# DLRM tower: dense features for the first layer taken from their own PSUM transpose step; MIX bank rotation, body order and dense reload wait rearranged

A Trainium2 kernel in raw Bass, reviewed for correctness before it was run.

## The reference

~~~python
import numpy as np
import jax
import jax.numpy as jnp
def _softmax(x, axis=-1):
    return jax.nn.softmax(x, axis=axis)
def _gelu(x):
    return jax.nn.gelu(x, approximate=True)
def _silu(x):
    return jax.nn.silu(x)
def _sigmoid(x):
    return jax.nn.sigmoid(x)
def _layernorm(x, axis=-1, eps=1e-05):
    m = jnp.mean(x, axis=axis, keepdims=True)
    v = jnp.var(x, axis=axis, keepdims=True)
    return (x - m) / jnp.sqrt(v + eps)
def _scatter_add(tgt, idx, src, axis=0):
    return tgt.at[idx].add(src)
def _segment_sum(src, seg, n):
    return jax.ops.segment_sum(src, seg, n)
kernel_name = 'mk_dlrm_tower_d1_rec_r8_f79c23'
def setup_inputs(seed: int=0):
    np.random.seed(seed)
    _w = jnp.asarray
    def _rec_inputs():
        import jax
        import jax.numpy as jnp
        _tk = jax.random.key(seed)
        ids = jnp.stack([jax.random.randint(jax.random.fold_in(_tk, 200 + f), (2048,), 0, v, jnp.int32) for f, v in enumerate([1000, 12500, 1000, 125000, 1250, 1000, 12500, 12500, 1000, 1250, 1250, 1000, 1000, 1250, 12500, 1000, 12500, 1000, 12500, 12500, 1000, 1000, 1250, 1000, 1250, 1000])], axis=1)
        tbl_0 = 0.05 * jax.random.normal(jax.random.fold_in(_tk, 500 + 0), (1000, 128), jnp.float32)
        tbl_1 = 0.05 * jax.random.normal(jax.random.fold_in(_tk, 500 + 1), (12500, 128), jnp.float32)
        tbl_2 = 0.05 * jax.random.normal(jax.random.fold_in(_tk, 500 + 2), (1000, 128), jnp.float32)
        tbl_3 = 0.05 * jax.random.normal(jax.random.fold_in(_tk, 500 + 3), (125000, 128), jnp.float32)
        tbl_4 = 0.05 * jax.random.normal(jax.random.fold_in(_tk, 500 + 4), (1250, 128), jnp.float32)
        tbl_5 = 0.05 * jax.random.normal(jax.random.fold_in(_tk, 500 + 5), (1000, 128), jnp.float32)
        tbl_6 = 0.05 * jax.random.normal(jax.random.fold_in(_tk, 500 + 6), (12500, 128), jnp.float32)
        tbl_7 = 0.05 * jax.random.normal(jax.random.fold_in(_tk, 500 + 7), (12500, 128), jnp.float32)
        tbl_8 = 0.05 * jax.random.normal(jax.random.fold_in(_tk, 500 + 8), (1000, 128), jnp.float32)
        tbl_9 = 0.05 * jax.random.normal(jax.random.fold_in(_tk, 500 + 9), (1250, 128), jnp.float32)
        tbl_10 = 0.05 * jax.random.normal(jax.random.fold_in(_tk, 500 + 10), (1250, 128), jnp.float32)
        tbl_11 = 0.05 * jax.random.normal(jax.random.fold_in(_tk, 500 + 11), (1000, 128), jnp.float32)
        tbl_12 = 0.05 * jax.random.normal(jax.random.fold_in(_tk, 500 + 12), (1000, 128), jnp.float32)
        tbl_13 = 0.05 * jax.random.normal(jax.random.fold_in(_tk, 500 + 13), (1250, 128), jnp.float32)
        tbl_14 = 0.05 * jax.random.normal(jax.random.fold_in(_tk, 500 + 14), (12500, 128), jnp.float32)
        tbl_15 = 0.05 * jax.random.normal(jax.random.fold_in(_tk, 500 + 15), (1000, 128), jnp.float32)
        tbl_16 = 0.05 * jax.random.normal(jax.random.fold_in(_tk, 500 + 16), (12500, 128), jnp.float32)
        tbl_17 = 0.05 * jax.random.normal(jax.random.fold_in(_tk, 500 + 17), (1000, 128), jnp.float32)
        tbl_18 = 0.05 * jax.random.normal(jax.random.fold_in(_tk, 500 + 18), (12500, 128), jnp.float32)
        tbl_19 = 0.05 * jax.random.normal(jax.random.fold_in(_tk, 500 + 19), (12500, 128), jnp.float32)
        tbl_20 = 0.05 * jax.random.normal(jax.random.fold_in(_tk, 500 + 20), (1000, 128), jnp.float32)
        tbl_21 = 0.05 * jax.random.normal(jax.random.fold_in(_tk, 500 + 21), (1000, 128), jnp.float32)
        tbl_22 = 0.05 * jax.random.normal(jax.random.fold_in(_tk, 500 + 22), (1250, 128), jnp.float32)
        tbl_23 = 0.05 * jax.random.normal(jax.random.fold_in(_tk, 500 + 23), (1000, 128), jnp.float32)
        tbl_24 = 0.05 * jax.random.normal(jax.random.fold_in(_tk, 500 + 24), (1250, 128), jnp.float32)
        tbl_25 = 0.05 * jax.random.normal(jax.random.fold_in(_tk, 500 + 25), (1000, 128), jnp.float32)
        _rk = jax.random.fold_in(_tk, 7)
        r_dense_features = -0.000520686 + 1.00062 * jax.random.normal(jax.random.fold_in(_rk, 101), (2048, 128), jnp.float32)
        W_top1 = 0.0405887 * jax.random.normal(jax.random.fold_in(_tk, 801), (607, 512), jnp.float32)
        W_top2 = 0.0441942 * jax.random.normal(jax.random.fold_in(_tk, 802), (512, 256), jnp.float32)
        W_top3 = 0.0625 * jax.random.normal(jax.random.fold_in(_tk, 803), (256, 1), jnp.float32)
        b_top1 = jnp.zeros((512,), jnp.float32)
        b_top2 = jnp.zeros((256,), jnp.float32)
        return (r_dense_features, ids, tbl_0, tbl_1, tbl_2, tbl_3, tbl_4, tbl_5, tbl_6, tbl_7, tbl_8, tbl_9, tbl_10, tbl_11, tbl_12, tbl_13, tbl_14, tbl_15, tbl_16, tbl_17, tbl_18, tbl_19, tbl_20, tbl_21, tbl_22, tbl_23, tbl_24, tbl_25, W_top1, b_top1, W_top2, b_top2, W_top3)
    r_dense_features, ids, tbl_0, tbl_1, tbl_2, tbl_3, tbl_4, tbl_5, tbl_6, tbl_7, tbl_8, tbl_9, tbl_10, tbl_11, tbl_12, tbl_13, tbl_14, tbl_15, tbl_16, tbl_17, tbl_18, tbl_19, tbl_20, tbl_21, tbl_22, tbl_23, tbl_24, tbl_25, W_top1, b_top1, W_top2, b_top2, W_top3 = _rec_inputs()
    def _L0_rec_setup():
        import jax, jax.numpy as jnp
        import numpy as np
        NUM_SPARSE = 26
        EMBED_DIM = 128
        BATCH = 2048
        key = jax.random.key(seed)
        k1, k2 = jax.random.split(key)
        dense_features = jax.random.normal(k1, (BATCH, EMBED_DIM), dtype=jnp.float32)
        sparse_features = jax.random.normal(k2, (BATCH, NUM_SPARSE, EMBED_DIM), dtype=jnp.float32)
        return {'dense_features': dense_features, 'sparse_features': sparse_features}
    _L0_rec_all = _L0_rec_setup()
    _L0_rec_in = {k: v for k, v in _L0_rec_all.items() if k in ()}
    del _L0_rec_all
    return {'r_dense_features': r_dense_features, 'ids': ids, 'tbl_0': tbl_0, 'tbl_1': tbl_1, 'tbl_2': tbl_2, 'tbl_3': tbl_3, 'tbl_4': tbl_4, 'tbl_5': tbl_5, 'tbl_6': tbl_6, 'tbl_7': tbl_7, 'tbl_8': tbl_8, 'tbl_9': tbl_9, 'tbl_10': tbl_10, 'tbl_11': tbl_11, 'tbl_12': tbl_12, 'tbl_13': tbl_13, 'tbl_14': tbl_14, 'tbl_15': tbl_15, 'tbl_16': tbl_16, 'tbl_17': tbl_17, 'tbl_18': tbl_18, 'tbl_19': tbl_19, 'tbl_20': tbl_20, 'tbl_21': tbl_21, 'tbl_22': tbl_22, 'tbl_23': tbl_23, 'tbl_24': tbl_24, 'tbl_25': tbl_25, 'W_top1': W_top1, 'b_top1': b_top1, 'W_top2': W_top2, 'b_top2': b_top2, 'W_top3': W_top3}
def reference(r_dense_features, ids, tbl_0, tbl_1, tbl_2, tbl_3, tbl_4, tbl_5, tbl_6, tbl_7, tbl_8, tbl_9, tbl_10, tbl_11, tbl_12, tbl_13, tbl_14, tbl_15, tbl_16, tbl_17, tbl_18, tbl_19, tbl_20, tbl_21, tbl_22, tbl_23, tbl_24, tbl_25, W_top1, b_top1, W_top2, b_top2, W_top3):
    import jax
    import jax.numpy as jnp
    def _L0_rec_ref(dense_features, sparse_features):
        import jax, jax.numpy as jnp
        import numpy as np
        NUM_SPARSE = 26
        EMBED_DIM = 128
        BATCH = 2048
        F = NUM_SPARSE + 1
        combined = jnp.concatenate([dense_features[:, None, :], sparse_features], axis=1)
        interactions = jnp.einsum('bfd,bgd->bfg', combined, combined)
        iu, ju = jnp.triu_indices(F, k=1)
        interactions_flat = interactions[:, iu, ju]
        return jnp.concatenate([dense_features, interactions_flat], axis=1)
    e = jnp.stack([tbl_0[ids[:, 0]], tbl_1[ids[:, 1]], tbl_2[ids[:, 2]], tbl_3[ids[:, 3]], tbl_4[ids[:, 4]], tbl_5[ids[:, 5]], tbl_6[ids[:, 6]], tbl_7[ids[:, 7]], tbl_8[ids[:, 8]], tbl_9[ids[:, 9]], tbl_10[ids[:, 10]], tbl_11[ids[:, 11]], tbl_12[ids[:, 12]], tbl_13[ids[:, 13]], tbl_14[ids[:, 14]], tbl_15[ids[:, 15]], tbl_16[ids[:, 16]], tbl_17[ids[:, 17]], tbl_18[ids[:, 18]], tbl_19[ids[:, 19]], tbl_20[ids[:, 20]], tbl_21[ids[:, 21]], tbl_22[ids[:, 22]], tbl_23[ids[:, 23]], tbl_24[ids[:, 24]], tbl_25[ids[:, 25]]], axis=1)
    z = _L0_rec_ref(r_dense_features, e)
    z = z.reshape(z.shape[0], -1)
    h = jnp.concatenate([z, r_dense_features], axis=1)
    h = jnp.maximum(h @ W_top1 + b_top1, 0.0)
    h = jnp.maximum(h @ W_top2 + b_top2, 0.0)
    y = h @ W_top3
    return y
_drawn_inputs = setup_inputs
def setup_inputs(seed=0):
    import zlib
    import numpy as np
    out = dict(_drawn_inputs(seed))
    spreads = {'b_top1': (0.0, 0.1), 'b_top2': (0.0, 0.1)}
    factors = {}
    for name, (base, spread) in spreads.items():
        noise = np.random.default_rng([zlib.crc32(name.encode()), seed]).standard_normal(out[name].shape)
        drawn = base * np.exp(spread * noise) if base else spread * noise
        out[name] = jnp.asarray(drawn.astype(out[name].dtype))
    for name, factor in factors.items():
        out[name] = (out[name] * factor).astype(out[name].dtype)
    return out
~~~

## The kernel before

This version passed the check below.

~~~python
import numpy as np
import concourse.bass as bass
from concourse import mybir
from contextlib import ExitStack
BATCH, DIM, TABLES = 2048, 128, 26
VOCAB = [1000, 12500, 1000, 125000, 1250, 1000, 12500, 12500, 1000, 1250, 1250, 1000, 1000, 1250,
         12500, 1000, 12500, 1000, 12500, 12500, 1000, 1000, 1250, 1000, 1250, 1000]
FEATURES = TABLES + 1
PAIRS = FEATURES * (FEATURES - 1) // 2
HIDDEN1, HIDDEN2 = 512, 256
LOOKUPS = 9
LOOKED_UP = [t for t in range(TABLES) if VOCAB[t] == 1000][:LOOKUPS]
GATHERED = [t for t in range(TABLES) if t not in LOOKED_UP]
ORDER = [0] + [t + 1 for t in GATHERED] + [t + 1 for t in LOOKED_UP]
def pair_rows():
    rows = []
    for r in range(FEATURES):
        for s in range(r + 1, FEATURES):
            a, b = sorted((ORDER[r], ORDER[s]))
            rows.append(DIM + a * FEATURES - a * (a + 1) // 2 + (b - a - 1))
    return rows
def dlrm_tower(nc, dense, ids_gathered, ids_looked_up, tables, w1_dense, w1_pairs, b1, w2, b2, w3,
               out):
    fp32, fp32r = mybir.dt.float32, mybir.dt.float32r
    i32, u32 = mybir.dt.int32, mybir.dt.uint32
    ALU, ACT = mybir.AluOpType, mybir.ActivationFunctionType
    TILE, TILES = 128, 4
    BLOCK = TILE * TILES
    BLOCKS = BATCH // BLOCK
    NG = len(GATHERED)
    ROWED = NG + 1
    EMBED = [list(range(f, min(f + 4, ROWED))) for f in range(0, ROWED, 4)]
    bank_of = {f: e for e, features in enumerate(EMBED) for f in features}
    CHUNKS = 8
    TROWS = 1000 // CHUNKS
    SIDE = FEATURES - 1
    HALF = 16
    GRAMS = TILE // 4 // HALF * TILES
    KCH = [128, 128, PAIRS - 256, DIM]
    N1, N2 = HIDDEN1 // 128, HIDDEN2 // 128
    ONE_HOTS = 9
    assert LOOKUPS * CHUNKS % ONE_HOTS == 0
    EARLY = 2
    lookups = [("lookup", i, h) for i in range(LOOKUPS) for h in range(2)]
    early, halves = lookups[:2 * EARLY], lookups[2 * EARLY:]
    embeds = [("embed", t, e) for t in range(TILES - 2) for e in range(len(EMBED))]
    PARTS = ((3,), (0,), (1, 2))
    LAST = len(PARTS) - 1
    own = [[("layer1", 0, 0)], [("layer1", 1, 0)], [("z", 0), ("z", 1)], [("z", 2)],
           [("layer1", 0, 1)], [("layer1", 1, 1)], [("layer1", 0, 2)], [("layer1", 1, 2)],
           [("layer1", 2, p) for p in range(3)], [("layer1", 3, p) for p in range(3)], "E",
           [("layer2", 0)], [("layer2", 1)], "E", [("layer3",)], "E", "E", "E", "E", "E", "E"]
    TAIL = [("place", i) for i in range(EARLY)] + [("pair", 1)] + halves[:1]
    spaces = own.count("E")
    for k, steps in enumerate(own):
        if steps == "E":
            n = len(embeds) // spaces
            spaces, steps, embeds = spaces - 1, embeds[:n], embeds[n:]
        TAIL += steps
        upto = -(-(k + 1) * len(halves) // len(own))
        if "E" in own[k + 1:k + 2]:
            upto += upto % 2
        TAIL += [s for s in halves[:upto] if s not in TAIL]
    assert len(TAIL) == len(set(TAIL))
    tile2, tile3 = ([("embed", t, e) for e in range(len(EMBED))] for t in (2, 3))
    BODY = [("gram", 0), ("gram", 1), ("gram", 2), *tile2, ("gram", 3), ("gram", 4),
            *early, *tile3[:-1], ("gram", 5), tile3[-1], ("dense",), ("pair", 0),
            ("split", EARLY + 1), ("gram", 6), ("gram", 7)]
    EMB_USES = [s for s in TAIL + BODY if s[0] == "embed" or (s in halves and s[2] == 1)]
    MIX_USES = [("gram", n) for n in range(GRAMS)] + [s for s in TAIL if s[0] == "z"] + [("none",)]
    MLP_USES = [("place", i) for i in range(EARLY)] + [("layer1", n) for n in range(N1)] + \
        [("layer2", n) for n in range(N2)] + [("layer3",), ("none",)]
    assert len(MLP_USES) % 2 == 0
    assert len(EMB_USES) % 3 == 0 and len(MIX_USES) % 3 == 0
    PAIR_TILES = [slice(0, TILES // 2), slice(TILES // 2, TILES)]
    PAIR_ACT = 11
    first_pair = [r * SIDE - r * (r - 1) // 2 for r in range(SIDE)]
    ctx = ExitStack()
    with ctx:
        def sb(name, shape, dt=fp32):
            return ctx.enter_context(nc.sbuf_tensor(name, shape, dt))
        def sem(name):
            return ctx.enter_context(nc.semaphore(name))
        def banks(name, n):
            return [ctx.enter_context(nc.psum_tensor(f"{name}{i}", [128, 512], fp32)) for i in range(n)]
        emb = sb("emb", [128, BLOCK, FEATURES])
        shared_at = nc.sbuf_base
        shared = sb("shared", [128, 2 * N1 * BLOCK])
        gram = nc.alloc_sbuf_tensor_at("gram", [128, SIDE, 128], fp32, offset=shared_at)
        h1h = nc.alloc_sbuf_tensor_at("h1h", [128, N1, BLOCK], fp32r, offset=shared_at)
        h1l = nc.alloc_sbuf_tensor_at("h1l", [128, N1, BLOCK], fp32r, offset=shared_at + N1 * BLOCK * 4)
        rows = sb("rows", [128, TILES, NG, DIM])
        dense_rows = sb("dense_rows", [128, TILES, DIM])
        shared_z_at = nc.sbuf_base
        shared_z = sb("shared_z", [128, TILES * SIDE * 32])
        turned = nc.alloc_sbuf_tensor_at("turned", [128, TILES, SIDE, 32], u32, offset=shared_z_at)
        zh = nc.alloc_sbuf_tensor_at("zh", [128, 3, BLOCK], fp32r, offset=shared_z_at)
        zl = nc.alloc_sbuf_tensor_at("zl", [128, 3, BLOCK], fp32r, offset=shared_z_at + 3 * BLOCK * 4)
        dense_h = sb("dense_h", [128, BLOCK], fp32r)
        dense_l = sb("dense_l", [128, BLOCK], fp32r)
        pairs = sb("pairs", [128, 4, PAIRS])
        gather_ids = sb("gather_ids", [128, TILES, NG], i32)
        w1h = sb("w1h", [128, 4, HIDDEN1], fp32r)
        w1l = sb("w1l", [128, 4, HIDDEN1], fp32r)
        w2h = sb("w2h", [128, N1, HIDDEN2], fp32r)
        w2l = sb("w2l", [128, N1, HIDDEN2], fp32r)
        w3_sb = sb("w3_sb", [128, N2])
        b1_sb = sb("b1_sb", [128, N1])
        b2_sb = sb("b2_sb", [128, N2])
        h1_full = sb("h1_full", [128, 2, BLOCK])
        table = sb("table", [128, 2, CHUNKS * DIM])
        table_h = sb("table_h", [128, 2, CHUNKS * DIM], fp32r)
        table_l = sb("table_l", [128, 2, CHUNKS * DIM], fp32r)
        lookup_ids = sb("lookup_ids", [128, 2, BLOCK], i32)
        one_hot = sb("one_hot", [128, ONE_HOTS, BLOCK], fp32r)
        row_number = sb("row_number", [128, CHUNKS])
        row_number_i = sb("row_number_i", [128, CHUNKS], i32)
        ident = sb("ident", [128, 128])
        y_rows = sb("y_rows", [128, TILE])
        h2 = pairs[:, :, :].rearrange("p j n -> p (j n)")[:, 0:N2 * BLOCK].rearrange("p (c n) -> p c n", c=N2)
        w1_stage = gram[:, 0:20, :].rearrange("p a b -> p (a b)").rearrange("p (c n) -> p c n", n=HIDDEN1)
        w2_stage = h1_full[:, :, :].rearrange("p a b -> p (a b)").rearrange("p (c n) -> p c n", n=HIDDEN2)
        emb_ps = banks("emb_ps", 3)
        mix_ps = banks("mix_ps", 3)
        mlp_ps = banks("mlp_ps", 2)
        weights_in = sem("weights_in")
        w1_sum = sem("w1_sum")
        w_high = sem("w_high")
        w_low = sem("w_low")
        zeroed = sem("zeroed")
        const_ready = sem("const_ready")
        ids_in = [sem(f"ids_in{t}") for t in range(TILES)]
        rows_in = [[sem(f"rows_in{t}_{e}") for e in range(len(EMBED))] for t in range(TILES)]
        gathering = sem("gathering")
        dense_in = sem("dense_in")
        table_in = [sem(f"table_in{s}") for s in range(2)]
        lids_in = [sem(f"lids_in{s}") for s in range(2)]
        table_high = sem("table_high")
        table_low = sem("table_low")
        hot_ready = sem("hot_ready")
        hot_used = sem("hot_used")
        emb_full = sem("emb_full")
        emb_copied = sem("emb_copied")
        mix_zeroed = sem("mix_zeroed")
        mix_full = sem("mix_full")
        mix_copied = sem("mix_copied")
        turn_done = sem("turn_done")
        pairs_done = sem("pairs_done")
        dense_high = sem("dense_high")
        dense_low = sem("dense_low")
        z_high = sem("z_high")
        mlp_full = sem("mlp_full")
        mlp_copied = sem("mlp_copied")
        h1_low = sem("h1_low")
        y_full = sem("y_full")
        y_out = sem("y_out")
        block = ctx.enter_context(nc.Block())
        def wait(engine, semaphore, count):
            if not (isinstance(count, int) and count <= 0):
                engine.wait_ge(semaphore, count)
        def lookup_no(b, i):
            return b * LOOKUPS + i
        def slot_uses(b, i):
            return b * len(range(i % 2, LOOKUPS, 2)) + i // 2 + 1
        def slot_before(b, i):
            return lookup_no(b, i - 2) if i >= 2 else lookup_no(b - 1, range(i, LOOKUPS, 2)[-1])
        def gathered_in(e):
            return len([f for f in EMBED[e] if f > 0])
        def hot_no(b, i, c):
            return lookup_no(b, i) * CHUNKS + c
        def hot_slot(i, c):
            return (i * CHUNKS + c) % ONE_HOTS
        def emb_no(b, use):
            return b * len(EMB_USES) + EMB_USES.index(use)
        def emb_bank(use):
            return emb_ps[EMB_USES.index(use) % 3]
        def mlp_bank(use):
            return mlp_ps[MLP_USES.index(use) % 2]
        def mlp_no(b, use):
            return (b if use[0] == "place" else b + 1) * len(MLP_USES) + MLP_USES.index(use)
        def mlp_done(b, use):
            return mlp_copied, mlp_no(b, use) + 3
        def mlp_before(b, use):
            return mlp_copied, mlp_no(b, use) + 1
        def mix_no(b, use):
            return b * len(MIX_USES) + MIX_USES.index(use)
        def mix_bank(use):
            return mix_ps[MIX_USES.index(use) % 3]
        def mix_done(b, use):
            return mix_copied, mix_no(b + 1, use) + 1
        def mix_before(b, use):
            n = MIX_USES.index(use) - 3
            return mix_done(b if n >= 0 else b - 1, MIX_USES[n])
        def run(steps, b, own, ahead):
            for what, *n in steps:
                if what in ahead and (isinstance(b, bass.RuntimeValue) or b < BLOCKS - 1):
                    ahead[what](b + 1, *n)
                if what in own and not (isinstance(b, int) and b < 0):
                    own[what](b, *n)
        def dense_columns():
            return emb[:, :, 0].rearrange("p (t q j) -> p t j q", t=TILES, j=4)
        def as_dense(ap):
            return ap.rearrange("p (t j q) -> p t j q", t=TILES, j=4)
        def z_no(b, c):
            return b * 3 + [u[1] for u in TAIL if u[0] == "z"].index(c)
        def input_done(b, c):
            if c == 3:
                return (dense_high, b + 1), (dense_low, b + 1)
            return (z_high, z_no(b, c) + 1), mix_done(b, ("z", c))
        def z_parts(c):
            if c == 3:
                return dense_h[:, :], dense_l[:, :]
            return zh[0:KCH[c], c, :], zl[0:KCH[c], c, :]
        @block.sync
        def _(sp):
            def load_ids(start, t):
                tile_ids = ids_gathered[t * TILE:, :]
                sp.dma_start(gather_ids[:, t, :], tile_ids[bass.ds(start, TILE), :]) \
                    .then_inc(ids_in[t], 16)
            def load_dense(start):
                sp.dma_start(dense_rows[:, :, :],
                             dense[bass.ds(start, BLOCK), :].rearrange("(t p) d -> p t d", p=TILE)) \
                    .then_inc(dense_in, 16)
            def load_lookup(b, start, i):
                wait(sp, table_low, slot_before(b, i) + 1)
                sp.dma_start(table[0:TROWS, i % 2, :],
                             tables[LOOKED_UP[i]].rearrange("(p c) d -> p (c d)", c=CHUNKS)) \
                    .then_inc(table_in[i % 2], 16)
                wait(sp, hot_ready, CHUNKS * (slot_before(b, i) + 1))
                sp.dma_start(lookup_ids[:, i % 2, :],
                             ids_looked_up[i:i + 1, bass.ds(start, BLOCK)].to_broadcast([128, BLOCK])) \
                    .then_inc(lids_in[i % 2], 16)
            load_ids(0, 0)
            load_lookup(0, 0, 0)
            load_ids(0, 1)
            load_lookup(0, 0, 1)
            for t in range(2, TILES):
                load_ids(0, t)
            load_dense(0)
            for i in range(2, 7):
                load_lookup(0, 0, i)
            sp.dma_start(w1_stage[:, 0, :], w1_pairs[0:128, :]).then_inc(weights_in, 16)
            sp.dma_start(w1_stage[:, 1, :], w1_pairs[128:256, :]).then_inc(weights_in, 16)
            sp.wait_ge(w1_sum, 1)
            sp.dma_start(w1_stage[0:KCH[2], 2, :], w1_pairs[256:PAIRS, :]).then_inc(weights_in, 16)
            sp.dma_start(w1_stage[:, 3, :], w1_dense[0:DIM, :]).then_inc(weights_in, 16)
            sp.dma_start(w1_stage[:, 4, :], w1_dense[DIM:2 * DIM, :]).then_inc(weights_in, 16)
            sp.dma_start(w2_stage, w2.rearrange("(c p) n -> p c n", p=128)).then_inc(weights_in, 16)
            sp.dma_start(w3_sb[:, :], w3).then_inc(weights_in, 16)
            sp.dma_start(b1_sb[:, :], b1).then_inc(weights_in, 16)
            sp.dma_start(b2_sb[:, :], b2).then_inc(weights_in, 16)
            for i in range(7, LOOKUPS):
                load_lookup(0, 0, i)
            with sp.Fori(0, BLOCKS - 1) as b:
                start = sp.snap((b + 1) * BLOCK)
                load_lookup(b + 1, start, 0)
                load_lookup(b + 1, start, 1)
                for t in range(TILES):
                    if t == TILES - 1:
                        load_lookup(b + 1, start, 2)
                        load_lookup(b + 1, start, 3)
                    sp.wait_ge(emb_full, (b * TILES + t + 1) * len(EMBED))
                    load_ids(start, t)
                for i in range(4, LOOKUPS):
                    load_lookup(b + 1, start, i)
                    if i == 5:
                        sp.wait_ge(emb_full, (b + 1) * TILES * len(EMBED))
                        load_dense(start)
        @block.gpsimd
        def _(pool):
            pool.memset(ident[:, :], 0.0).then_inc(zeroed, 1)
            pool.iota(row_number_i[:, :], pattern=[[1, CHUNKS]], base=0, channel_multiplier=CHUNKS) \
                .then_inc(zeroed, 1)
            pool.wait_ge(zeroed, 2)
            pool.affine_select(out=ident[:, :], in_=ident[:, :], compare_op=ALU.not_equal, fill=1.0,
                               base=0, pattern=[[-1, 128]], channel_multiplier=1).then_inc(const_ready, 1)
            pool.tensor_copy(row_number[:, :], row_number_i[:, :]).then_inc(const_ready, 1)
            def gather(b, fresh=False):
                for t in range(TILES):
                    pool.wait_ge(ids_in[t], 16 * (b + 1))
                    if not fresh:
                        pool.wait_ge(emb_full, ((b - 1) * TILES + t + 1) * len(EMBED))
                        pool.sem_inc(gathering, 1)
                    for g in range(NG):
                        pool.indirect_dma_start(
                            out=rows[:, t, g, :], out_offset=None, in_=tables[GATHERED[g]],
                            in_offset=bass.IndirectOffsetOnAxis(ap=gather_ids[:, t, g:g + 1], axis=0),
                        ).then_inc(rows_in[t][bank_of[g + 1]], 16)
            gather(0, fresh=True)
            with pool.Fori(1, BLOCKS) as b:
                gather(b)
        @block.tensor
        def _(pe):
            def embed(b, t, e):
                if e == 0:
                    pe.wait_ge(dense_in, 16 * (b + 1))
                pe.wait_ge(rows_in[t][e], 16 * gathered_in(e) * (b + 1))
                wait(pe, emb_copied, emb_no(b, ("embed", t, e)) - 2)
                bank = emb_bank(("embed", t, e))
                for k, f in enumerate(EMBED[e]):
                    src = rows[:, t, f - 1, :] if f > 0 else dense_rows[:, t, :]
                    last = pe.transpose(bank[:, 128 * k:128 * k + 128], src, ident[:, :])
                last.then_inc(emb_full, 1)
            def lookup(b, i, h):
                if i < EARLY:
                    bank = mlp_bank(("place", i))
                else:
                    bank = emb_bank(("lookup", i, 1))
                if h == 0:
                    if i < EARLY:
                        pe.wait_ge(*mlp_before(b, ("place", i)))
                    else:
                        wait(pe, emb_copied, emb_no(b, ("lookup", i, 1)) - 2)
                    pe.wait_ge(table_low, lookup_no(b, i) + 1)
                for c in range(h * CHUNKS // 2, (h + 1) * CHUNKS // 2):
                    pe.wait_ge(hot_ready, hot_no(b, i, c) + 1)
                    hot = one_hot[0:TROWS, hot_slot(i, c), :]
                    cols = slice(DIM * c, DIM * c + DIM)
                    pe.matmul(bank[:, :], table_h[0:TROWS, i % 2, cols], hot,
                              start=(c == 0), stop=False)
                    last = pe.matmul(bank[:, :], table_l[0:TROWS, i % 2, cols], hot,
                                     start=False, stop=(c == CHUNKS - 1))
                    last.then_inc(hot_used, 1)
            def grams(b, n):
                if n % 2 == 0:
                    need = [u for u in EMB_USES if u[0] == "lookup" or u[1] == n // 2]
                    pe.wait_ge(emb_copied, emb_no(b, need[-1]) + 1)
                pe.wait_ge(*mix_before(b, ("gram", n)))
                bank = mix_bank(("gram", n))
                for q in range(HALF):
                    for j in range(4):
                        s = 4 * (n * HALF + q) + j
                        last = pe.matmul(bank[32 * j:32 * j + SIDE, SIDE * q:SIDE * q + SIDE],
                                         emb[:, s, 1:FEATURES], emb[:, s, 0:SIDE], start=True, stop=True)
                last.then_inc(mix_full, 1)
            def z(b, c):
                pe.wait_ge(pairs_done, 2 * (b + 1))
                pe.wait_ge(*mix_before(b, ("z", c)))
                for t in range(TILES):
                    last = pe.transpose(mix_bank(("z", c))[0:KCH[c], 128 * t:128 * t + 128],
                                        pairs[:, t, 128 * c:128 * c + KCH[c]], ident[:, :])
                last.then_inc(mix_full, 2 if c == 2 else 1)
            def layer1(b, n, part):
                if part == 0:
                    pe.wait_ge(*mlp_before(b, ("layer1", n)))
                if n == 0 and part == 0:
                    pe.wait_ge(w_low, 2)
                for c in PARTS[part]:
                    k, cols = KCH[c], slice(128 * n, 128 * n + 128)
                    high, low = z_parts(c)
                    high_done, low_done = input_done(b, c)
                    pe.wait_ge(*high_done)
                    pe.matmul(mlp_bank(("layer1", n))[:, :], w1h[0:k, c, cols], high, start=(c == 3), stop=False)
                    pe.matmul(mlp_bank(("layer1", n))[:, :], w1l[0:k, c, cols], high, start=False, stop=False)
                    pe.wait_ge(*low_done)
                    last = pe.matmul(mlp_bank(("layer1", n))[:, :], w1h[0:k, c, cols], low,
                                     start=False, stop=(c == 2))
                if part == LAST:
                    last.then_inc(mlp_full, 1)
            def layer2(b, n):
                pe.wait_ge(*mlp_before(b, ("layer2", n)))
                for c in range(N1):
                    cols = slice(128 * n, 128 * n + 128)
                    pe.wait_ge(*mlp_done(b, ("layer1", c)))
                    pe.matmul(mlp_bank(("layer2", n))[:, :], w2h[:, c, cols], h1h[:, c, :], start=(c == 0), stop=False)
                    pe.matmul(mlp_bank(("layer2", n))[:, :], w2l[:, c, cols], h1h[:, c, :], start=False, stop=False)
                    pe.wait_ge(h1_low, b * N1 + c + 1)
                    last = pe.matmul(mlp_bank(("layer2", n))[:, :], w2h[:, c, cols], h1l[:, c, :],
                                     start=False, stop=(c == N1 - 1))
                last.then_inc(mlp_full, 1)
            def layer3(b):
                pe.wait_ge(*mlp_before(b, ("layer3",)))
                pe.wait_ge(*mlp_done(b, ("layer2", N2 - 1)))
                for c in range(N2):
                    for t in range(TILES):
                        last = pe.matmul(mlp_bank(("layer3",))[32 * t:32 * t + 1, 0:TILE], w3_sb[:, c:c + 1],
                                         h2[:, c, TILE * t:TILE * t + TILE], start=(c == 0), stop=(c == N2 - 1))
                last.then_inc(y_full, 1)
            def block_body(b):
                run(BODY, b, {"gram": grams, "embed": embed}, {"lookup": lookup})
                run(TAIL, b, {"z": z, "layer1": layer1, "layer2": layer2, "layer3": layer3}, ahead)
            ahead = {"lookup": lookup, "embed": embed}
            pe.wait_ge(const_ready, 2)
            run(BODY, -1, {}, {"lookup": lookup})
            run(TAIL, -1, {}, ahead)
            pe.wait_ge(mix_zeroed, 3)
            with pe.Fori(0, BLOCKS - 1) as b:
                block_body(b)
            block_body(BLOCKS - 1)
        @block.scalar
        def _(act):
            def embed(b, t, e):
                act.wait_ge(emb_full, (b * TILES + t) * len(EMBED) + e + 1)
                if (t, e) == (0, 0):
                    wait(act, dense_low, b)
                k = len(EMBED[e])
                act.activation(emb[:, t * TILE:(t + 1) * TILE, EMBED[e][0]:EMBED[e][0] + k],
                               emb_bank(("embed", t, e))[:, 0:128 * k].rearrange("p (k s) -> p s k", k=k),
                               ACT.Copy).then_inc(emb_copied, 1)
            def split_high(b, i):
                act.wait_ge(table_in[i % 2], 16 * slot_uses(b, i))
                wait(act, hot_used, CHUNKS * (slot_before(b, i) + 1))
                act.activation(table_h[0:TROWS, i % 2, :], table[0:TROWS, i % 2, :], ACT.Copy) \
                    .then_inc(table_high, 1)
            def lookup(b, i, h):
                if h == 1 and i >= EARLY:
                    act.wait_ge(hot_used, CHUNKS * (lookup_no(b, i) + 1))
                    act.activation(emb[:, :, ROWED + i], emb_bank(("lookup", i, 1))[:, :], ACT.Copy) \
                        .then_inc(emb_copied, 1)
                if h == 0 and 0 < i < LOOKUPS - 1 and i != EARLY:
                    split_high(b, i + 1)
            def place(b, i):
                wait(act, mix_full, mix_no(b - 1, ("gram", GRAMS - 1)) + 1)
                act.wait_ge(hot_used, CHUNKS * (lookup_no(b, i) + 1))
                act.activation(emb[:, :, ROWED + i], mlp_bank(("place", i))[:, :], ACT.Copy) \
                    .then_inc(mlp_copied, 1)
            def pair(b, k):
                act.wait_ge(turn_done, TILES * b + PAIR_TILES[k].stop)
                for r in range(SIDE if k == 0 else PAIR_ACT):
                    last = act.activation(pairs[:, PAIR_TILES[k], first_pair[r]:first_pair[r] + SIDE - r],
                                          turned[:, PAIR_TILES[k], r, r:SIDE].bitcast(fp32), ACT.Copy)
                if k == 1:
                    last.then_inc(pairs_done, 1)
            def z(b, c):
                act.wait_ge(mix_full, mix_no(b, ("z", c)) + 1)
                act.wait_ge(pairs_done, 2 * (b + 1))
                act.activation(z_parts(c)[0], mix_bank(("z", c))[0:KCH[c], :], ACT.Copy).then_inc(z_high, 1)
            def dense_part(b):
                act.wait_ge(emb_copied, emb_no(b, ("embed", TILES - 1, 0)) + 1)
                act.activation(as_dense(dense_h[:, :]), dense_columns(), ACT.Copy).then_inc(dense_high, 1)
            def layer1(b, n, part):
                if part == LAST:
                    act.wait_ge(mlp_full, b * (N1 + N2) + n + 1)
                    if n >= 2:
                        act.wait_ge(h1_low, b * N1 + n - 1)
                    act.activation(h1_full[:, n % 2, :], mlp_bank(("layer1", n))[:, :], ACT.Relu,
                                   bias=b1_sb[:, n:n + 1])
                    act.activation(h1h[:, n, :], mlp_bank(("layer1", n))[:, :], ACT.Relu,
                                   bias=b1_sb[:, n:n + 1]).then_inc(mlp_copied, 1)
            def layer2(b, n):
                act.wait_ge(mlp_full, b * (N1 + N2) + N1 + n + 1)
                act.activation(h2[:, n, :], mlp_bank(("layer2", n))[:, :], ACT.Relu,
                               bias=b2_sb[:, n:n + 1]).then_inc(mlp_copied, 1)
            def layer3(b):
                act.wait_ge(y_full, b + 1)
                act.wait_ge(y_out, 16 * (b + 1))
                act.activation(y_rows[:, :].rearrange("o (q j) -> o j q", j=4),
                               mlp_bank(("layer3",))[:, 0:TILE].rearrange("o (j q) -> o j q", j=4),
                               ACT.Copy).then_inc(mlp_copied, 2)
                act.wait_ge(*mlp_done(b, ("layer3",)))
                act.dma_start(out[bass.ds(b * BLOCK, BLOCK), :].rearrange("(t s) o -> t (s o)", t=TILES),
                              y_rows[0:128:32, :]).then_inc(y_out, 16)
            def block_body(b):
                if not isinstance(b, int):
                    split_high(b + 1, 0)
                    split_high(b + 1, 1)
                run(BODY, b, {"embed": embed, "dense": dense_part, "pair": pair}, {"lookup": lookup, "split": split_high})
                if isinstance(b, int):
                    act.wait_ge(*mlp_done(b - 1, ("layer3",)))
                    act.sem_inc(mlp_copied, EARLY)
                run(TAIL, b, {"pair": pair, "z": z, "layer1": layer1, "layer2": layer2, "layer3": layer3},
                    ahead)
            ahead = {"place": place, "lookup": lookup, "embed": embed}
            act.sem_inc(mlp_copied, len(MLP_USES))
            act.sem_inc(y_out, 16)
            split_high(0, 0)
            split_high(0, 1)
            run(BODY, -1, {}, {"lookup": lookup, "split": split_high})
            near_end = TAIL.index(("lookup", LOOKUPS - 2, 1))
            run(TAIL[:near_end], -1, {}, ahead)
            act.wait_ge(w1_sum, 2)
            act.activation(w1h[:, :, :], w1_stage[:, 0:4, :], ACT.Copy).then_inc(w_high, 1)
            act.activation(w2h[:, :, :], w2_stage, ACT.Copy).then_inc(w_high, 1)
            run(TAIL[near_end:], -1, {}, ahead)
            with act.Fori(0, BLOCKS - 1) as b:
                block_body(b)
            block_body(BLOCKS - 1)
            act.wait_ge(y_out, 16 * (BLOCKS + 1))
        @block.vector
        def _(dve):
            def split_low(b, i):
                dve.wait_ge(table_high, lookup_no(b, i) + 1)
                wait(dve, hot_used, CHUNKS * (slot_before(b, i) + 1))
                dve.tensor_tensor(table_l[0:TROWS, i % 2, :], table[0:TROWS, i % 2, :],
                                  table_h[0:TROWS, i % 2, :].bitcast(fp32), ALU.subtract) \
                    .then_inc(table_low, 1)
            def hots(b, i, h):
                if h == 0:
                    dve.wait_ge(lids_in[i % 2], 16 * slot_uses(b, i))
                for c in range(h * CHUNKS // 2, (h + 1) * CHUNKS // 2):
                    wait(dve, hot_used, hot_no(b, i, c) + 1 - ONE_HOTS)
                    dve.tensor_scalar(one_hot[0:TROWS, hot_slot(i, c), :], lookup_ids[0:TROWS, i % 2, :],
                                      row_number[0:TROWS, c:c + 1], None, ALU.is_equal) \
                        .then_inc(hot_ready, 1)
            def lookup(b, i, h):
                if i + 1 < LOOKUPS:
                    hots(b, i + 1, h)
                if h == 0 and EARLY < i < LOOKUPS - 1:
                    split_low(b, i + 1)
            def grams(b, n):
                dve.wait_ge(mix_full, mix_no(b, ("gram", n)) + 1)
                dve.tensor_copy(gram[:, :, HALF * n:HALF * n + HALF].rearrange("p r q -> p q r"),
                                mix_bank(("gram", n))[:, 0:SIDE * HALF].rearrange("p (q r) -> p q r", r=SIDE)) \
                    .then_inc(mix_copied, 1)
            def turn(b, t):
                dve.wait_ge(*mix_done(b, ("gram", 2 * t + 1)))
                dve.transpose(turned[:, t, :, :], gram[:, :, 32 * t:32 * t + 32].bitcast(u32)) \
                    .then_inc(turn_done, 1)
            def pair(b, k):
                dve.wait_ge(turn_done, TILES * (b + 1))
                for r in range(PAIR_ACT, SIDE):
                    last = dve.tensor_copy(pairs[:, PAIR_TILES[k], first_pair[r]:first_pair[r] + SIDE - r],
                                           turned[:, PAIR_TILES[k], r, r:SIDE].bitcast(fp32))
                last.then_inc(pairs_done, 1)
            def z(b, c):
                dve.wait_ge(z_high, z_no(b, c) + 1)
                (high, low), src = z_parts(c), mix_bank(("z", c))[0:KCH[c], :]
                dve.tensor_tensor(low, src, high.bitcast(fp32), ALU.subtract) \
                    .then_inc(mix_copied, 2 if c == 2 else 1)
            def dense_part(b):
                dve.wait_ge(dense_high, b + 1)
                dve.tensor_tensor(as_dense(dense_l[:, :]), dense_columns(), as_dense(dense_h[:, :]).bitcast(fp32),
                                  ALU.subtract).then_inc(dense_low, 1)
            def layer1(b, n, part):
                if part == LAST:
                    dve.wait_ge(*mlp_done(b, ("layer1", n)))
                    dve.tensor_tensor(h1l[:, n, :], h1_full[:, n % 2, :], h1h[:, n, :].bitcast(fp32),
                                      ALU.subtract).then_inc(h1_low, 1)
            def block_body(b):
                for n in range(GRAMS):
                    grams(b, n)
                    if n == 6:
                        dense_part(b)
                    if n % 2 == 1:
                        turn(b, n // 2)
                    if not isinstance(b, int):
                        for step, *m in begin[n]:
                            step(b + 1, *m)
                run(TAIL, b, {"pair": pair, "z": z, "layer1": layer1}, {"lookup": lookup})
            begin = [[(split_low, 0), (hots, 0, 0)], [(split_low, 1), (hots, 0, 1)], [], [],
                     [(hots, 1, 0), (hots, 1, 1), (hots, 2, 0), (split_low, 2), (hots, 2, 1)], [],
                     [(split_low, 3)], []]
            dve.memset(w1_stage[:, 2, :], 0.0).then_inc(w1_sum, 1)
            for bank in mix_ps:
                dve.memset(bank[:, :], 0.0).then_inc(mix_zeroed, 1)
            dve.sem_inc(mix_copied, len(MIX_USES))
            dve.wait_ge(const_ready, 2)
            for steps in begin:
                for step, *m in steps:
                    step(0, *m)
            near_end = TAIL.index(("lookup", LOOKUPS - 3, 0))
            run(TAIL[:near_end], -1, {}, {"lookup": lookup})
            dve.wait_ge(weights_in, 16 * 9)
            dve.tensor_tensor(w1_stage[:, 3, :], w1_stage[:, 3, :], w1_stage[:, 4, :], ALU.add) \
                .then_inc(w1_sum, 1)
            run(TAIL[near_end:], -1, {}, {"lookup": lookup})
            dve.wait_ge(w_high, 2)
            dve.tensor_tensor(w1l[:, :, :], w1_stage[:, 0:4, :], w1h[:, :, :].bitcast(fp32), ALU.subtract) \
                .then_inc(w_low, 1)
            dve.tensor_tensor(w2l[:, :, :], w2_stage, w2h[:, :, :].bitcast(fp32), ALU.subtract) \
                .then_inc(w_low, 1)
            dve.wait_ge(w_low, 2)
            with dve.Fori(0, BLOCKS - 1) as b:
                block_body(b)
            block_body(BLOCKS - 1)
def kernel(**inputs):
    import concourse.bacc as bacc
    from concourse.bass_utils import run_bass_kernel_spmd
    ids = np.asarray(inputs["ids"])
    w1 = np.asarray(inputs["W_top1"])
    arrays = {
        "dense": np.ascontiguousarray(inputs["r_dense_features"]),
        "ids_gathered": np.ascontiguousarray(ids[:, GATHERED]),
        "ids_looked_up": np.ascontiguousarray(ids[:, LOOKED_UP].T),
        "w1_dense": np.ascontiguousarray(np.concatenate([w1[:DIM], w1[DIM + PAIRS:]])),
        "w1_pairs": np.ascontiguousarray(w1[pair_rows()]),
        "b1": np.ascontiguousarray(np.asarray(inputs["b_top1"]).reshape(-1, 128).T),
        "w2": np.ascontiguousarray(inputs["W_top2"]),
        "b2": np.ascontiguousarray(np.asarray(inputs["b_top2"]).reshape(-1, 128).T),
        "w3": np.ascontiguousarray(np.asarray(inputs["W_top3"]).reshape(-1, 128).T),
    }
    for t in range(TABLES):
        arrays[f"table{t}"] = np.ascontiguousarray(inputs[f"tbl_{t}"])
    nc = bacc.Bacc("TRN2", target_bir_lowering=False, num_devices=1)
    ap = {name: nc.dram_tensor(name, a.shape, mybir.dt.from_np(a.dtype), kind="ExternalInput").ap()
          for name, a in arrays.items()}
    out = nc.dram_tensor("y", (BATCH, 1), mybir.dt.float32, kind="ExternalOutput").ap()
    dlrm_tower(nc, ap["dense"], ap["ids_gathered"], ap["ids_looked_up"],
               [ap[f"table{t}"] for t in range(TABLES)], ap["w1_dense"], ap["w1_pairs"],
               ap["b1"], ap["w2"], ap["b2"], ap["w3"], out)
    return run_bass_kernel_spmd(nc, [arrays], core_ids=[0]).results[0]["y"]
~~~

## The change

The dense input to layer 1 used to be read back from column 0 of `emb` by two strided copies, with semaphores of their own. Now it becomes a fourth "z" step: TensorE transposes `dense_rows` into a MIX bank, ScalarE writes the rounded high part into `dense_h`, and VectorE subtracts to get `dense_l`. The step fills the unused twelfth place in the MIX rotation, so all four layer-1 chunks share `z_high` and `mix_copied`. `dense_high` and `dense_low` go away, and the body order becomes simpler.

~~~diff
--- before.py
+++ after.py
@@ -49,9 +49,9 @@
     own = [[("layer1", 0, 0)], [("layer1", 1, 0)], [("z", 0), ("z", 1)], [("z", 2)],
            [("layer1", 0, 1)], [("layer1", 1, 1)], [("layer1", 0, 2)], [("layer1", 1, 2)],
            [("layer1", 2, p) for p in range(3)], [("layer1", 3, p) for p in range(3)], "E",
            [("layer2", 0)], [("layer2", 1)], "E", [("layer3",)], "E", "E", "E", "E", "E", "E"]
-    TAIL = [("place", i) for i in range(EARLY)] + [("pair", 1)] + halves[:1]
+    TAIL = [("place", i) for i in range(EARLY)] + [("z", 3), ("pair", 1)] + halves[:1]
     spaces = own.count("E")
     for k, steps in enumerate(own):
         if steps == "E":
             n = len(embeds) // spaces
@@ -61,14 +61,13 @@
         if "E" in own[k + 1:k + 2]:
             upto += upto % 2
         TAIL += [s for s in halves[:upto] if s not in TAIL]
     assert len(TAIL) == len(set(TAIL))
-    tile2, tile3 = ([("embed", t, e) for e in range(len(EMBED))] for t in (2, 3))
-    BODY = [("gram", 0), ("gram", 1), ("gram", 2), *tile2, ("gram", 3), ("gram", 4),
-            *early, *tile3[:-1], ("gram", 5), tile3[-1], ("dense",), ("pair", 0),
-            ("split", EARLY + 1), ("gram", 6), ("gram", 7)]
+    BODY = [("gram", 0), ("gram", 1), ("gram", 2)] + [("embed", 2, e) for e in range(len(EMBED))]
+    BODY += [("gram", 3), ("gram", 4)] + early + [("embed", 3, e) for e in range(len(EMBED))]
+    BODY += [("pair", 0), ("split", EARLY + 1)] + [("gram", n) for n in range(5, GRAMS)]
     EMB_USES = [s for s in TAIL + BODY if s[0] == "embed" or (s in halves and s[2] == 1)]
-    MIX_USES = [("gram", n) for n in range(GRAMS)] + [s for s in TAIL if s[0] == "z"] + [("none",)]
+    MIX_USES = [("gram", n) for n in range(GRAMS)] + [s for s in TAIL if s[0] == "z"]
     MLP_USES = [("place", i) for i in range(EARLY)] + [("layer1", n) for n in range(N1)] + \
         [("layer2", n) for n in range(N2)] + [("layer3",), ("none",)]
     assert len(MLP_USES) % 2 == 0
     assert len(EMB_USES) % 3 == 0 and len(MIX_USES) % 3 == 0
@@ -145,10 +144,8 @@
         mix_full = sem("mix_full")
         mix_copied = sem("mix_copied")
         turn_done = sem("turn_done")
         pairs_done = sem("pairs_done")
-        dense_high = sem("dense_high")
-        dense_low = sem("dense_low")
         z_high = sem("z_high")
         mlp_full = sem("mlp_full")
         mlp_copied = sem("mlp_copied")
         h1_low = sem("h1_low")
@@ -196,18 +193,12 @@
                 if what in ahead and (isinstance(b, bass.RuntimeValue) or b < BLOCKS - 1):
                     ahead[what](b + 1, *n)
                 if what in own and not (isinstance(b, int) and b < 0):
                     own[what](b, *n)
-        def dense_columns():
-            return emb[:, :, 0].rearrange("p (t q j) -> p t j q", t=TILES, j=4)
-        def as_dense(ap):
-            return ap.rearrange("p (t j q) -> p t j q", t=TILES, j=4)
+        def z_columns(ap):
+            return ap.rearrange("p (t q j) -> p t j q", t=TILES, j=4)
         def z_no(b, c):
-            return b * 3 + [u[1] for u in TAIL if u[0] == "z"].index(c)
-        def input_done(b, c):
-            if c == 3:
-                return (dense_high, b + 1), (dense_low, b + 1)
-            return (z_high, z_no(b, c) + 1), mix_done(b, ("z", c))
+            return b * len(KCH) + [u[1] for u in TAIL if u[0] == "z"].index(c)
         def z_parts(c):
             if c == 3:
                 return dense_h[:, :], dense_l[:, :]
             return zh[0:KCH[c], c, :], zl[0:KCH[c], c, :]
@@ -263,9 +254,9 @@
                     load_ids(start, t)
                 for i in range(4, LOOKUPS):
                     load_lookup(b + 1, start, i)
                     if i == 5:
-                        sp.wait_ge(emb_full, (b + 1) * TILES * len(EMBED))
+                        sp.wait_ge(mix_full, mix_no(b, ("z", 3)) + 1)
                         load_dense(start)
         @block.gpsimd
         def _(pool):
             pool.memset(ident[:, :], 0.0).then_inc(zeroed, 1)
@@ -333,27 +324,28 @@
                         last = pe.matmul(bank[32 * j:32 * j + SIDE, SIDE * q:SIDE * q + SIDE],
                                          emb[:, s, 1:FEATURES], emb[:, s, 0:SIDE], start=True, stop=True)
                 last.then_inc(mix_full, 1)
             def z(b, c):
-                pe.wait_ge(pairs_done, 2 * (b + 1))
+                if c != 3:
+                    pe.wait_ge(pairs_done, 2 * (b + 1))
                 pe.wait_ge(*mix_before(b, ("z", c)))
                 for t in range(TILES):
-                    last = pe.transpose(mix_bank(("z", c))[0:KCH[c], 128 * t:128 * t + 128],
-                                        pairs[:, t, 128 * c:128 * c + KCH[c]], ident[:, :])
-                last.then_inc(mix_full, 2 if c == 2 else 1)
+                    src = dense_rows[:, t, :] if c == 3 else pairs[:, t, 128 * c:128 * c + KCH[c]]
+                    last = pe.transpose(mix_bank(("z", c))[0:KCH[c], 128 * t:128 * t + 128], src,
+                                        ident[:, :])
+                last.then_inc(mix_full, 1)
             def layer1(b, n, part):
                 if part == 0:
                     pe.wait_ge(*mlp_before(b, ("layer1", n)))
                 if n == 0 and part == 0:
                     pe.wait_ge(w_low, 2)
                 for c in PARTS[part]:
                     k, cols = KCH[c], slice(128 * n, 128 * n + 128)
                     high, low = z_parts(c)
-                    high_done, low_done = input_done(b, c)
-                    pe.wait_ge(*high_done)
+                    pe.wait_ge(z_high, z_no(b, c) + 1)
                     pe.matmul(mlp_bank(("layer1", n))[:, :], w1h[0:k, c, cols], high, start=(c == 3), stop=False)
                     pe.matmul(mlp_bank(("layer1", n))[:, :], w1l[0:k, c, cols], high, start=False, stop=False)
-                    pe.wait_ge(*low_done)
+                    pe.wait_ge(*mix_done(b, ("z", c)))
                     last = pe.matmul(mlp_bank(("layer1", n))[:, :], w1h[0:k, c, cols], low,
                                      start=False, stop=(c == 2))
                 if part == LAST:
                     last.then_inc(mlp_full, 1)
@@ -390,10 +382,8 @@
         @block.scalar
         def _(act):
             def embed(b, t, e):
                 act.wait_ge(emb_full, (b * TILES + t) * len(EMBED) + e + 1)
-                if (t, e) == (0, 0):
-                    wait(act, dense_low, b)
                 k = len(EMBED[e])
                 act.activation(emb[:, t * TILE:(t + 1) * TILE, EMBED[e][0]:EMBED[e][0] + k],
                                emb_bank(("embed", t, e))[:, 0:128 * k].rearrange("p (k s) -> p s k", k=k),
                                ACT.Copy).then_inc(emb_copied, 1)
@@ -422,13 +412,14 @@
                 if k == 1:
                     last.then_inc(pairs_done, 1)
             def z(b, c):
                 act.wait_ge(mix_full, mix_no(b, ("z", c)) + 1)
-                act.wait_ge(pairs_done, 2 * (b + 1))
-                act.activation(z_parts(c)[0], mix_bank(("z", c))[0:KCH[c], :], ACT.Copy).then_inc(z_high, 1)
-            def dense_part(b):
-                act.wait_ge(emb_copied, emb_no(b, ("embed", TILES - 1, 0)) + 1)
-                act.activation(as_dense(dense_h[:, :]), dense_columns(), ACT.Copy).then_inc(dense_high, 1)
+                high, src = z_parts(c)[0], mix_bank(("z", c))[0:KCH[c], :]
+                if c == 3:
+                    high, src = high.rearrange("p (t j q) -> p t j q", t=TILES, j=4), z_columns(src)
+                else:
+                    act.wait_ge(pairs_done, 2 * (b + 1))
+                act.activation(high, src, ACT.Copy).then_inc(z_high, 1)
             def layer1(b, n, part):
                 if part == LAST:
                     act.wait_ge(mlp_full, b * (N1 + N2) + n + 1)
                     if n >= 2:
@@ -453,9 +444,9 @@
             def block_body(b):
                 if not isinstance(b, int):
                     split_high(b + 1, 0)
                     split_high(b + 1, 1)
-                run(BODY, b, {"embed": embed, "dense": dense_part, "pair": pair}, {"lookup": lookup, "split": split_high})
+                run(BODY, b, {"embed": embed, "pair": pair}, {"lookup": lookup, "split": split_high})
                 if isinstance(b, int):
                     act.wait_ge(*mlp_done(b - 1, ("layer3",)))
                     act.sem_inc(mlp_copied, EARLY)
                 run(TAIL, b, {"pair": pair, "z": z, "layer1": layer1, "layer2": layer2, "layer3": layer3},
@@ -514,33 +505,30 @@
                 last.then_inc(pairs_done, 1)
             def z(b, c):
                 dve.wait_ge(z_high, z_no(b, c) + 1)
                 (high, low), src = z_parts(c), mix_bank(("z", c))[0:KCH[c], :]
-                dve.tensor_tensor(low, src, high.bitcast(fp32), ALU.subtract) \
-                    .then_inc(mix_copied, 2 if c == 2 else 1)
-            def dense_part(b):
-                dve.wait_ge(dense_high, b + 1)
-                dve.tensor_tensor(as_dense(dense_l[:, :]), dense_columns(), as_dense(dense_h[:, :]).bitcast(fp32),
-                                  ALU.subtract).then_inc(dense_low, 1)
+                high = high.bitcast(fp32)
+                if c == 3:
+                    low, high = (x.rearrange("p (t j q) -> p t j q", t=TILES, j=4) for x in (low, high))
+                    src = z_columns(src)
+                dve.tensor_tensor(low, src, high, ALU.subtract).then_inc(mix_copied, 1)
             def layer1(b, n, part):
                 if part == LAST:
                     dve.wait_ge(*mlp_done(b, ("layer1", n)))
                     dve.tensor_tensor(h1l[:, n, :], h1_full[:, n % 2, :], h1h[:, n, :].bitcast(fp32),
                                       ALU.subtract).then_inc(h1_low, 1)
             def block_body(b):
                 for n in range(GRAMS):
                     grams(b, n)
-                    if n == 6:
-                        dense_part(b)
-                    if n % 2 == 1:
-                        turn(b, n // 2)
                     if not isinstance(b, int):
                         for step, *m in begin[n]:
                             step(b + 1, *m)
+                    if n % 2 == 1:
+                        turn(b, n // 2)
                 run(TAIL, b, {"pair": pair, "z": z, "layer1": layer1}, {"lookup": lookup})
             begin = [[(split_low, 0), (hots, 0, 0)], [(split_low, 1), (hots, 0, 1)], [], [],
-                     [(hots, 1, 0), (hots, 1, 1), (hots, 2, 0), (split_low, 2), (hots, 2, 1)], [],
-                     [(split_low, 3)], []]
+                     [(hots, 1, 0), (hots, 1, 1), (hots, 2, 0), (split_low, 2), (hots, 2, 1)],
+                     [], [(split_low, 3)], []]
             dve.memset(w1_stage[:, 2, :], 0.0).then_inc(w1_sum, 1)
             for bank in mix_ps:
                 dve.memset(bank[:, :], 0.0).then_inc(mix_zeroed, 1)
             dve.sem_inc(mix_copied, len(MIX_USES))
~~~

## The check

The check is the build for the chip, then a run in the instruction-level simulator with its race detector on. The run must end, and the outputs must be finite and agree with the reference within bounds. The ways it can end:

A. it passes
B. a data race: two accesses to the same memory (SBUF, PSUM or DRAM) that nothing orders, a PSUM bank conflict among them
C. a semaphore race: a wait that different increments can meet, or an increment or clear that is not ordered with a wait and can change what the wait sees
D. deadlock or hang: instructions wait on each other for ever, whether the build finds the cycle, the simulator stops, or the run times out
E. NaN or inf turns up in an output or on the way
F. wrong values: finite, but they differ from the reference by more than the check allows
G. a read of memory that was never written or still holds another tile's data, or an access out of bounds
H. the build refuses the kernel: no space, an operand or instruction that the hardware rules do not allow, or a check of the builder such as low-precision accumulation
I. the chip stops the program with an error

## The review, before the run

**MIX bank rotation.** `MIX_USES` is now gram 0–7, z3, z0, z1, z2, which is 12 entries as before.
- Banks are index % 3: z3 takes bank 2, z0 bank 0, z1 bank 1, z2 bank 2.
- `mix_before` gives z3 after gram 5, z0 after gram 6, z1 after gram 7 and z2 after z3. The next block's grams 0, 1, 2 follow z0, z1, z2. Each pair shares one bank.
- Every step now adds 1 to `mix_full` and 1 to `mix_copied`, so 12 per block. The initial `dve.sem_inc(mix_copied, len(MIX_USES))` is still 12. The old double increments for c == 2 are gone on both PE and DVE.
- PE, ACT and DVE all meet the z steps in TAIL order 3, 0, 1, 2. `z_no` uses 4 per block with that same order, so the `z_high` wait for z3 is 4b+1 and for z0 is 4b+2.
- ACT and DVE never read a z bank together, because DVE waits on `z_high` first.

**`dense_rows` reuse.** This deserves the least trust, because the buffer now has a later reader.
- SP waits `mix_full >= mix_no(b, ("z", 3)) + 1`, which is 12b+9, before `load_dense(start)`. The ninth increment of block b is the last dense transpose.
- Every `embed(b, t, 0)` stands earlier in PE order, so its reads are covered too.
- The z3 read follows the `dense_in` wait made by PE in `embed`.

**`dense_h` and `dense_l` reuse.**
- ACT z(b,3) waits on PE's z(b,3), which follows all of layer1(b-1) in PE order.
- That layer1 waited `mix_done(b-1, ("z", 3))`, so DVE's earlier read of `dense_h` is ordered as well.
- DVE writes `dense_l` only after `z_high`, so the same chain covers it.

**`emb` after the removed wait.** `dense_low` in ACT `embed` protected the DVE read of column 0, which no longer exists. The remaining readers are grams. PE issues them before the next block's embeds, and `emb_full` carries that order.

**Aliases.**
- `turned` shares space with `zh`/`zl`. ACT still waits `pairs_done` for c != 3, and DVE follows through `z_high`. z3 touches neither region, so skipping `pairs_done` there is sound.
- `gram`/`h1h` and `pairs`/`h2` keep their chains through PE order.

**Deadlock.**
- z3 on PE needs gram 5 copied. DVE reaches that after `begin[4]`, which needs PE's early lookups and ACT's `split_high(b+1, 2)`. Both stand before tile-3 embeds, and neither needs gram 5.
- ACT reaches z3 after `pair` 0 (turns 0 and 1), split 3 and the two places (early lookups, gram 7). None of these waits on z3.
- DVE's z3 is at the head of its TAIL after gram 7, ahead of the hots that later PE lookups need, and PE's z3 comes before those lookups.
- SP's new wait sits after lookup 5, whose `hot_ready` wait already needs DVE past z3. PE wants the next `dense_in` only at the first embed space, much later.
- Moving `begin[n]` before `turn` matters only at n == 1. Its split and hots depend on the previous tail, on ACT's block-start splits and on SP's loads for lookups 0 and 1, none of which needs turn 0.

**EMB rotation.** Embed order is unchanged and there are still 27 uses. Gram 5 merely moves behind `("embed", 3, 4)`.

**Layout.** Sample 128t+4q+j must land in column 128t+32j+q to match `turned`. Source `(t q j) -> t j q` and destination `(t j q)` do exactly that. Shapes are [128, 4, 4, 32] on all operands, three free dimensions as before. DVE has one PSUM input only.

**Prologue and last block.** z is not in any `ahead` map, so pass -1 skips it. The last block runs z(3,3) with no reload behind it.

**Uninitialised reads and numerics.** Four transposes fill all 512 columns on 128 partitions. Unused gram partitions hold memset zeros or finite older data. High/low values are the same as before, since `emb` was a plain copy of the same transpose.

No removed name is still referenced.

Chances: A 91, B 3, C 1, D 2, E 0.5, F 1, G 0.5, H 1, I 0.

Forecast: A.

## The result

The version passed the check.

## Which parts matter

Each of these was run through the same check:

- the change without its part at lines 267 to 342 (from `sp.wait_ge(emb_full, (b + 1) * TILES * len(EMBED))`) of the kernel before: was refused by the build ("IndexError: slice (Some(384), Some(512), None) for dimension 2 is out of range [0, 351] for [128, 4, 351] /   line 378, in _: block_body(b) /   line 371, in block_body: run(TAIL, b, {"z": z, "layer1": layer1, "layer2": layer2, "layer3": layer3}, ahead)")

## Why

**What the runs settle.** The whole change passed. With the part from line 267 to 342 left out, the build refused the kernel: "slice (Some(384), Some(512), None) for dimension 2 is out of range [0, 351]". The old PE `z` has no case for c == 3, so it slices `pairs` from 128·3 to 128·3 + 128, and `pairs` has 351 columns. The new `src = dense_rows[:, t, :] if c == 3 else ...` is therefore needed. That run stops at the build, so it says nothing about the reload wait or the `mix_full` increments in the same part. The rest below is counted from the code.

**MIX counts.** z3 takes the place of `("none",)`, so there are still 12 uses. The order is gram 0–7, z3, z0, z1, z2, because both `MIX_USES` and `z_no` take the z order from TAIL.
- PE adds 12 to `mix_full` per block and DVE adds 12 to `mix_copied`.
- z3 of block b is the ninth, so `mix_done` waits for 12 + 12b + 9, the initial `sem_inc` of 12 included.
- z3 shares bank 2 with gram 5 before it and z2 after it, and `mix_before` waits for each predecessor.

Had `2 if c == 2 else 1` stayed, a block would have counted 13. Waits in later blocks would then have been released early, by one more step for each block passed (not run).

**Place of z3 in TAIL.** `layer1` part 0 uses c == 3 and waits `z_high` for z3. On PE, z3 comes before `("layer1", 0, 0)` in TAIL. Had z3 stood after it, PE would have waited at `layer1` for a high part whose transpose PE had yet to issue (not run).

**`dense_rows`.** It now has a later reader, the z3 transposes.
- SP waits `mix_full` for 12b + 9 before `load_dense(start)`, so all four transposes have read it.
- PE's earlier `embed` wait on `dense_in` covers the data's arrival.
- A second chain exists. SP has just passed `load_lookup(b + 1, start, 5)`, which waits for all hots of lookup 3 of the next block.
- DVE makes those hots in TAIL after its own z3. That step waited `z_high`, and ScalarE's z3 waited `mix_full`.
- By this count the reload would have been covered at that position with the old `emb_full` wait too. A reload moved up among the first lookups would not have been. Neither was run.

**`dense_h` and `dense_l`.** ScalarE overwrites `dense_h` only after PE's z3 of the same block, which follows the previous block's `layer1` in PE order. That `layer1` waited `mix_done(b, ("z", c))`, so DVE had also finished reading `dense_h`. DVE writes `dense_l` after `z_high`, on the same chain. ScalarE's `dense_low` wait guarded column 0 of `emb` against overwriting while DVE read it. That read is gone, so dropping the wait is sound.

**`pairs_done` skipped for z3.** It orders the pair copies before the reads of `pairs` and before writes to `zh`, which lies over `turned`. z3 touches none of these, so it needs no such wait.

**Sample order.** A gram column holds sample 128t + 4q + j at partition 32j + q after the turn, and the other chunks follow that order. `z_columns` reads PSUM as `(t q j) -> t j q`, and the destination is viewed as `(t j q)`. A plain copy would have paired dense features with other samples' interactions, finite but wrong (not run).

**Progress.** PE's gram 5 moved behind the last tile-3 embed. The early lookups that feed `begin[4]` still stand before it. Moving `begin[n]` ahead of `turn` matters only at n == 1, where none of its waits needs turn 0.

## On a chip

The pass does not show the time taken, or whether rounding to fp32r on a chip gives the same high and low parts as the simulator; nothing shown settles either. The z3 step reads PSUM with a stride of four fp32 elements, and the Trainium skill's PSUM page, with its 8-byte cachelines, gives reason to measure that cost.

## The review in hindsight

The forecast was right. The deciding steps were the recount of the MIX rotation ("12 entries as before") with equal increments on PE and DVE, and the chain for `dense_h` through the previous block's `layer1` and its `mix_done` wait. The layout check on `z_columns` closed one way to finite wrong values.

One small flaw lies in the place given the least trust. The review names the `dense_rows` reload as the riskiest, and later notes that lookup 5's `hot_ready` wait "already needs DVE past z3". It uses that only against deadlock. The same chain also orders the reload behind the z3 transposes, so at that position the place had two guards, and the trust it deserved was higher than stated.

## What to carry to other kernels

When a new kind of step joins a shared bank rotation, recount uses, increments and predecessors over a whole block on every engine, and check every engine's handler for the operands and waits in which the step differs. Here the run without PE's case for the step (and without the new reload wait) failed at the build, with a slice beyond 351 columns. When a buffer gains a later reader, move the reload's guard to that reader, and follow the waits the loading engine has already passed, since they may or may not cover it. Guard PSUM by bank and quadrant with semaphores, as the Trainium skill's PSUM page asks.
